# DLRM tower in raw Bass: completion signals of the first two MLP layers regrouped, and the gather queue's nops marked as not fusable

A Trainium2 kernel in raw Bass, reviewed for correctness before it was run.

## The reference

~~~python
import numpy as np
import jax
import jax.numpy as jnp
def _softmax(x, axis=-1):
    return jax.nn.softmax(x, axis=axis)
def _gelu(x):
    return jax.nn.gelu(x, approximate=True)
def _silu(x):
    return jax.nn.silu(x)
def _sigmoid(x):
    return jax.nn.sigmoid(x)
def _layernorm(x, axis=-1, eps=1e-05):
    m = jnp.mean(x, axis=axis, keepdims=True)
    v = jnp.var(x, axis=axis, keepdims=True)
    return (x - m) / jnp.sqrt(v + eps)
def _scatter_add(tgt, idx, src, axis=0):
    return tgt.at[idx].add(src)
def _segment_sum(src, seg, n):
    return jax.ops.segment_sum(src, seg, n)
kernel_name = 'mk_dlrm_tower_d1_rec_r8_55c258'
def setup_inputs(seed: int=0):
    np.random.seed(seed)
    _w = jnp.asarray
    def _rec_inputs():
        import jax
        import jax.numpy as jnp
        _tk = jax.random.key(seed)
        ids = jnp.stack([jax.random.randint(jax.random.fold_in(_tk, 200 + f), (2048,), 0, v, jnp.int32) for f, v in enumerate([12500, 1250, 1000, 12500, 1250, 1250, 1000, 125000, 1000, 1000, 12500, 1000, 1250, 1000, 12500, 1000, 1250, 1000, 12500, 1000, 1000, 12500, 12500, 12500, 1250, 1250])], axis=1)
        tbl_0 = 0.05 * jax.random.normal(jax.random.fold_in(_tk, 500 + 0), (12500, 128), jnp.float32)
        tbl_1 = 0.05 * jax.random.normal(jax.random.fold_in(_tk, 500 + 1), (1250, 128), jnp.float32)
        tbl_2 = 0.05 * jax.random.normal(jax.random.fold_in(_tk, 500 + 2), (1000, 128), jnp.float32)
        tbl_3 = 0.05 * jax.random.normal(jax.random.fold_in(_tk, 500 + 3), (12500, 128), jnp.float32)
        tbl_4 = 0.05 * jax.random.normal(jax.random.fold_in(_tk, 500 + 4), (1250, 128), jnp.float32)
        tbl_5 = 0.05 * jax.random.normal(jax.random.fold_in(_tk, 500 + 5), (1250, 128), jnp.float32)
        tbl_6 = 0.05 * jax.random.normal(jax.random.fold_in(_tk, 500 + 6), (1000, 128), jnp.float32)
        tbl_7 = 0.05 * jax.random.normal(jax.random.fold_in(_tk, 500 + 7), (125000, 128), jnp.float32)
        tbl_8 = 0.05 * jax.random.normal(jax.random.fold_in(_tk, 500 + 8), (1000, 128), jnp.float32)
        tbl_9 = 0.05 * jax.random.normal(jax.random.fold_in(_tk, 500 + 9), (1000, 128), jnp.float32)
        tbl_10 = 0.05 * jax.random.normal(jax.random.fold_in(_tk, 500 + 10), (12500, 128), jnp.float32)
        tbl_11 = 0.05 * jax.random.normal(jax.random.fold_in(_tk, 500 + 11), (1000, 128), jnp.float32)
        tbl_12 = 0.05 * jax.random.normal(jax.random.fold_in(_tk, 500 + 12), (1250, 128), jnp.float32)
        tbl_13 = 0.05 * jax.random.normal(jax.random.fold_in(_tk, 500 + 13), (1000, 128), jnp.float32)
        tbl_14 = 0.05 * jax.random.normal(jax.random.fold_in(_tk, 500 + 14), (12500, 128), jnp.float32)
        tbl_15 = 0.05 * jax.random.normal(jax.random.fold_in(_tk, 500 + 15), (1000, 128), jnp.float32)
        tbl_16 = 0.05 * jax.random.normal(jax.random.fold_in(_tk, 500 + 16), (1250, 128), jnp.float32)
        tbl_17 = 0.05 * jax.random.normal(jax.random.fold_in(_tk, 500 + 17), (1000, 128), jnp.float32)
        tbl_18 = 0.05 * jax.random.normal(jax.random.fold_in(_tk, 500 + 18), (12500, 128), jnp.float32)
        tbl_19 = 0.05 * jax.random.normal(jax.random.fold_in(_tk, 500 + 19), (1000, 128), jnp.float32)
        tbl_20 = 0.05 * jax.random.normal(jax.random.fold_in(_tk, 500 + 20), (1000, 128), jnp.float32)
        tbl_21 = 0.05 * jax.random.normal(jax.random.fold_in(_tk, 500 + 21), (12500, 128), jnp.float32)
        tbl_22 = 0.05 * jax.random.normal(jax.random.fold_in(_tk, 500 + 22), (12500, 128), jnp.float32)
        tbl_23 = 0.05 * jax.random.normal(jax.random.fold_in(_tk, 500 + 23), (12500, 128), jnp.float32)
        tbl_24 = 0.05 * jax.random.normal(jax.random.fold_in(_tk, 500 + 24), (1250, 128), jnp.float32)
        tbl_25 = 0.05 * jax.random.normal(jax.random.fold_in(_tk, 500 + 25), (1250, 128), jnp.float32)
        _rk = jax.random.fold_in(_tk, 7)
        r_dense_features = -0.000520686 + 1.00062 * jax.random.normal(jax.random.fold_in(_rk, 101), (2048, 128), jnp.float32)
        W_top1 = 0.0405887 * jax.random.normal(jax.random.fold_in(_tk, 801), (607, 512), jnp.float32)
        W_top2 = 0.0441942 * jax.random.normal(jax.random.fold_in(_tk, 802), (512, 256), jnp.float32)
        W_top3 = 0.0625 * jax.random.normal(jax.random.fold_in(_tk, 803), (256, 1), jnp.float32)
        b_top1 = jnp.zeros((512,), jnp.float32)
        b_top2 = jnp.zeros((256,), jnp.float32)
        return (r_dense_features, ids, tbl_0, tbl_1, tbl_2, tbl_3, tbl_4, tbl_5, tbl_6, tbl_7, tbl_8, tbl_9, tbl_10, tbl_11, tbl_12, tbl_13, tbl_14, tbl_15, tbl_16, tbl_17, tbl_18, tbl_19, tbl_20, tbl_21, tbl_22, tbl_23, tbl_24, tbl_25, W_top1, b_top1, W_top2, b_top2, W_top3)
    r_dense_features, ids, tbl_0, tbl_1, tbl_2, tbl_3, tbl_4, tbl_5, tbl_6, tbl_7, tbl_8, tbl_9, tbl_10, tbl_11, tbl_12, tbl_13, tbl_14, tbl_15, tbl_16, tbl_17, tbl_18, tbl_19, tbl_20, tbl_21, tbl_22, tbl_23, tbl_24, tbl_25, W_top1, b_top1, W_top2, b_top2, W_top3 = _rec_inputs()
    def _L0_rec_setup():
        import jax, jax.numpy as jnp
        import numpy as np
        NUM_SPARSE = 26
        EMBED_DIM = 128
        BATCH = 2048
        key = jax.random.key(seed)
        k1, k2 = jax.random.split(key)
        dense_features = jax.random.normal(k1, (BATCH, EMBED_DIM), dtype=jnp.float32)
        sparse_features = jax.random.normal(k2, (BATCH, NUM_SPARSE, EMBED_DIM), dtype=jnp.float32)
        return {'dense_features': dense_features, 'sparse_features': sparse_features}
    _L0_rec_all = _L0_rec_setup()
    _L0_rec_in = {k: v for k, v in _L0_rec_all.items() if k in ()}
    del _L0_rec_all
    return {'r_dense_features': r_dense_features, 'ids': ids, 'tbl_0': tbl_0, 'tbl_1': tbl_1, 'tbl_2': tbl_2, 'tbl_3': tbl_3, 'tbl_4': tbl_4, 'tbl_5': tbl_5, 'tbl_6': tbl_6, 'tbl_7': tbl_7, 'tbl_8': tbl_8, 'tbl_9': tbl_9, 'tbl_10': tbl_10, 'tbl_11': tbl_11, 'tbl_12': tbl_12, 'tbl_13': tbl_13, 'tbl_14': tbl_14, 'tbl_15': tbl_15, 'tbl_16': tbl_16, 'tbl_17': tbl_17, 'tbl_18': tbl_18, 'tbl_19': tbl_19, 'tbl_20': tbl_20, 'tbl_21': tbl_21, 'tbl_22': tbl_22, 'tbl_23': tbl_23, 'tbl_24': tbl_24, 'tbl_25': tbl_25, 'W_top1': W_top1, 'b_top1': b_top1, 'W_top2': W_top2, 'b_top2': b_top2, 'W_top3': W_top3}
def reference(r_dense_features, ids, tbl_0, tbl_1, tbl_2, tbl_3, tbl_4, tbl_5, tbl_6, tbl_7, tbl_8, tbl_9, tbl_10, tbl_11, tbl_12, tbl_13, tbl_14, tbl_15, tbl_16, tbl_17, tbl_18, tbl_19, tbl_20, tbl_21, tbl_22, tbl_23, tbl_24, tbl_25, W_top1, b_top1, W_top2, b_top2, W_top3):
    import jax
    import jax.numpy as jnp
    def _L0_rec_ref(dense_features, sparse_features):
        import jax, jax.numpy as jnp
        import numpy as np
        NUM_SPARSE = 26
        EMBED_DIM = 128
        BATCH = 2048
        F = NUM_SPARSE + 1
        combined = jnp.concatenate([dense_features[:, None, :], sparse_features], axis=1)
        interactions = jnp.einsum('bfd,bgd->bfg', combined, combined)
        iu, ju = jnp.triu_indices(F, k=1)
        interactions_flat = interactions[:, iu, ju]
        return jnp.concatenate([dense_features, interactions_flat], axis=1)
    e = jnp.stack([tbl_0[ids[:, 0]], tbl_1[ids[:, 1]], tbl_2[ids[:, 2]], tbl_3[ids[:, 3]], tbl_4[ids[:, 4]], tbl_5[ids[:, 5]], tbl_6[ids[:, 6]], tbl_7[ids[:, 7]], tbl_8[ids[:, 8]], tbl_9[ids[:, 9]], tbl_10[ids[:, 10]], tbl_11[ids[:, 11]], tbl_12[ids[:, 12]], tbl_13[ids[:, 13]], tbl_14[ids[:, 14]], tbl_15[ids[:, 15]], tbl_16[ids[:, 16]], tbl_17[ids[:, 17]], tbl_18[ids[:, 18]], tbl_19[ids[:, 19]], tbl_20[ids[:, 20]], tbl_21[ids[:, 21]], tbl_22[ids[:, 22]], tbl_23[ids[:, 23]], tbl_24[ids[:, 24]], tbl_25[ids[:, 25]]], axis=1)
    z = _L0_rec_ref(r_dense_features, e)
    z = z.reshape(z.shape[0], -1)
    h = jnp.concatenate([z, r_dense_features], axis=1)
    h = jnp.maximum(h @ W_top1 + b_top1, 0.0)
    h = jnp.maximum(h @ W_top2 + b_top2, 0.0)
    y = h @ W_top3
    return y
_drawn_inputs = setup_inputs
def setup_inputs(seed=0):
    import zlib
    import numpy as np
    out = dict(_drawn_inputs(seed))
    spreads = {'b_top1': (0.0, 0.1), 'b_top2': (0.0, 0.1)}
    factors = {}
    for name, (base, spread) in spreads.items():
        noise = np.random.default_rng([zlib.crc32(name.encode()), seed]).standard_normal(out[name].shape)
        drawn = base * np.exp(spread * noise) if base else spread * noise
        out[name] = jnp.asarray(drawn.astype(out[name].dtype))
    for name, factor in factors.items():
        out[name] = (out[name] * factor).astype(out[name].dtype)
    return out
~~~

## The kernel before

This version failed with a data race:

~~~text
PsumBankConflict: PSUM bank conflict (core 0): Activation READ(ps_1) and the earlier PE WRITE(ps_1) both use PSUM bank 4, partitions 0-31, and nothing orders them: the earlier instruction is PE instruction #289 and engine Activation is only synchronized with PE instructions through #270. Two engines may not access one 2048-byte PSUM bank within the same 32-partition quadrant at the same time, reads included and whether or not their bytes overlap (here partitions 0-127 on PE and 0-127 on Activation): the bank is one single-ported RAM per partition and the hardware does not arbitrate. On trn2 the NEFF runs to completion and NRT reports TRAINIUM_NC_ERROR_TYPE_PSUM_COLLISION (NRT_EXEC_COMPLETED_WITH_ERR, code 1004), a colliding read can return corrupted data and a colliding Activation or DVE write is mostly dropped; measured for every pairing of a PE write, an Activation read or write and a DVE read or write in one block, clean across quadrants and across banks. Order the two with a semaphore wait, or put them on different banks. (neuron-cc's scheduler fences such pairs, in a pass concourse does not run; Tile serializes the accesses to each PSUM bank.)
Prior Instruction I-975 :  PE Matmult out=[dt.float32@ps_1_set+256:[[1024, 128], [1, 256]]] in=[dt.float32r@pairs_hi_set+384:[[1792, 128], [448, 4], [1, 64]], dt.float32r@w1_hi_set+3200:[[4096, 128], [1, 128]]] start_tensor_calc=False stop_tensor_calc=False tile_size=(128, 128) tile_position=(0, 0) 
[cut]
~~~

~~~python
import concourse.bass as bass
from concourse import mybir
from contextlib import ExitStack
F32 = mybir.dt.float32
F32R = mybir.dt.float32r
I32 = mybir.dt.int32
ALU = mybir.AluOpType
ACT = mybir.ActivationFunctionType
P = 128
TABLES = 26
FEATS = TABLES + 1
SLOTS = 28
WIDE = 32
TILES = 16
BLOCKS = TILES // 2
QUAD = 4
QUADS = SLOTS // QUAD
GROUP = 4
BATCH = 4
BATCHES = P // (GROUP * BATCH)
COLS = SLOTS // GROUP
HALF = P // GROUP
H1, H2 = 512, 256
K1, K2 = H1 // P, H2 // P
N = 2 * P
def dlrm(nc, x, ids, tables, w_dense, w_pairs, b1, w2, b2, w3, y):
    x_v = x.rearrange("(p t) d -> p t d", t=TILES)
    ids_v = ids.rearrange("(p t) f -> p t f", t=TILES)
    ctx = ExitStack()
    with ctx:
        def sb(name, shape, dt=F32):
            return ctx.enter_context(nc.sbuf_tensor(name, shape, dt))
        def pb(name, shape):
            return ctx.enter_context(nc.psum_tensor(name, shape, F32))
        def sem(name):
            return ctx.enter_context(nc.semaphore(name))
        idx = [sb(f"idx{i}", [P, TABLES], I32) for i in range(2)]
        rows = [sb(f"rows{i}", [P, FEATS, P]) for i in range(2)]
        et_hi = [sb(f"et_hi{i}", [P, P, WIDE], F32R) for i in range(2)]
        et_lo = [sb(f"et_lo{i}", [P, P, WIDE], F32R) for i in range(2)]
        xt_hi = sb("xt_hi", [P, GROUP, 2, HALF], F32R)
        xt_lo = sb("xt_lo", [P, GROUP, 2, HALF], F32R)
        gram = sb("gram", [P, SLOTS, 2 * HALF])
        pairs = sb("pairs", [P, GROUP, COLS, 2 * HALF])
        pairs_hi = sb("pairs_hi", [P, GROUP, COLS, 2 * HALF], F32R)
        pairs_lo = sb("pairs_lo", [P, GROUP, COLS, 2 * HALF], F32R)
        h1 = sb("h1", [P, K1, N])
        h2 = sb("h2", [P, K2, 2, P])
        y_sb = sb("y_sb", [P, TILES])
        w1 = sb("w1", [P, COLS + 2, H1])
        w1_hi = sb("w1_hi", [P, COLS + 1, H1], F32R)
        w1_lo = sb("w1_lo", [P, COLS + 1, H1], F32R)
        w2_sb = sb("w2_sb", [P, K1, H2])
        w3_sb = sb("w3_sb", [P, K2])
        b1_sb = sb("b1_sb", [P, K1])
        b2_sb = sb("b2_sb", [P, K2])
        ident = sb("ident", [P, P])
        ps_t = [pb(f"ps_t{i}", [P, QUAD, P]) for i in range(2)]
        ps_g = [pb(f"ps_g{i}", [P, BATCH * GROUP * SLOTS + 64]) for i in range(2)]
        ps_1 = pb("ps_1", [P, K1, N])
        ps_2 = pb("ps_2", [P, K2, N])
        ps_y = pb("ps_y", [P, 512])
        weights_in = sem("weights_in")
        ident_ready = sem("ident_ready")
        zeros_ready = sem("zeros_ready")
        w1_steps = sem("w1_steps")
        idx_in = [sem(f"idx_in{i}") for i in range(2)]
        x_in = [sem(f"x_in{i}") for i in range(2)]
        gathered = [[sem(f"gathered{i}_{q}") for q in range(QUADS)] for i in range(2)]
        transposed = sem("transposed")
        hi_ready = sem("hi_ready")
        lo_ready = sem("lo_ready")
        gram_ready = sem("gram_ready")
        gram_dve = sem("gram_dve")
        gram_act = sem("gram_act")
        pairs_in = [sem(f"pairs_in{i}") for i in range(GROUP)]
        pairs_hi_ready = sem("pairs_hi_ready")
        pairs_lo_ready = sem("pairs_lo_ready")
        layer1 = sem("layer1")
        h1_ready = sem("h1_ready")
        layer2 = sem("layer2")
        h2_ready = sem("h2_ready")
        layer3 = sem("layer3")
        y_ready = sem("y_ready")
        y_out = sem("y_out")
        def quad(q):
            return range(QUAD * q, min(QUAD * q + QUAD, FEATS))
        def quad_slots(t, q):
            return t[:, :, QUAD * q:QUAD * q + len(quad(q))].rearrange("p b f -> p f b")
        def stationary(t, g):
            return t[:, GROUP * g:GROUP * (g + 1), :].rearrange("p b f -> p (b f)")
        def moving(t, g):
            return t[:, GROUP * g:GROUP * (g + 1), 0:SLOTS]
        def strip_out(par, m, i):
            s0 = HALF * par + BATCH * m
            return gram[32 * i:32 * i + 32, :, s0:s0 + BATCH].rearrange("p g s -> p s g")
        def strip_in(m, i):
            a = ps_g[m % 2][32 * i:32 * i + 32, 0:BATCH * GROUP * SLOTS]
            return a.rearrange("p (s c g) -> p s c g", s=BATCH, c=GROUP)[:, :, i, :]
        block = ctx.enter_context(nc.Block())
        @block.sync
        def _(sp):
            def load_tile(par, tile):
                sp.dma_start(idx[par][:, :], ids_v[:, bass.ds(tile, 1), :].rearrange("p t f -> p (t f)")).then_inc(idx_in[par], 16)
                sp.dma_start(rows[par][:, 0, :], x_v[:, bass.ds(tile, 1), :].rearrange("p t d -> p (t d)")).then_inc(x_in[par], 16)
            def move_pairs(n):
                for i in range(GROUP):
                    sp.wait_ge(gram_dve if i < 2 else gram_act, 2 * BATCHES * (n + 1))
                    for j in range(GROUP):
                        sp.dma_start(pairs[32 * j:32 * j + 32, i, :, :],
                                     gram[32 * i:32 * i + 32, COLS * j:COLS * (j + 1), :]).then_inc(pairs_in[i], 16)
            load_tile(0, 0)
            load_tile(1, 1)
            sp.dma_start(w1[:, 0:COLS, :], w_pairs).then_inc(weights_in, 16)
            sp.dma_start(w1[:, COLS:COLS + 2, :], w_dense).then_inc(weights_in, 16)
            sp.dma_start(w2_sb[:, :, :], w2.rearrange("(k p) n -> p k n", p=P)).then_inc(weights_in, 16)
            sp.dma_start(b1_sb[:, :], b1).then_inc(weights_in, 16)
            sp.dma_start(b2_sb[:, :], b2).then_inc(weights_in, 16)
            sp.dma_start(w3_sb[:, :], w3).then_inc(weights_in, 16)
            with sp.Fori(0, BLOCKS - 1) as n:
                for par in range(2):
                    sp.wait_ge(transposed, 2 * QUADS * n + QUADS * (par + 1))
                    load_tile(par, 2 * n + 2 + par)
                move_pairs(n)
            move_pairs(BLOCKS - 1)
            sp.wait_ge(y_ready, BLOCKS)
            sp.dma_start(y.rearrange("(p t) o -> p (t o)", t=TILES), y_sb[:, :]).then_inc(y_out, 16)
            sp.wait_ge(y_out, 16)
        @block.gpsimd
        def _(pool):
            pool.memset(ident[:, :], 0.0).then_inc(ident_ready, 1)
            pool.wait_ge(ident_ready, 1)
            pool.affine_select(out=ident[:, :], in_=ident[:, :], compare_op=ALU.not_equal, fill=1.0,
                               base=0, pattern=[[-1, P]], channel_multiplier=1).then_inc(ident_ready, 1)
            def gather_tile(par, uses, freed):
                pool.wait_ge(idx_in[par], 16 * uses)
                pool.nop()
                for q in range(QUADS):
                    if freed is not None:
                        pool.wait_ge(transposed, freed + q + 1)
                        pool.nop()
                    for f in quad(q):
                        if f:
                            pool.indirect_dma_start(
                                rows[par][:, f, :], None, tables[f - 1],
                                bass.IndirectOffsetOnAxis(idx[par][:, f - 1:f], 0)).then_inc(gathered[par][q], 16)
            for par in range(2):
                gather_tile(par, 1, None)
            with pool.Fori(0, BLOCKS - 1) as m:
                for par in range(2):
                    gather_tile(par, m + 2, 2 * QUADS * m + QUADS * par)
        @block.tensor
        def _(pe):
            pe.wait_ge(ident_ready, 2)
            pe.wait_ge(zeros_ready, 4)
            pe.wait_ge(w1_steps, 3)
            pe.wait_ge(weights_in, 6 * 16)
            with pe.Fori(0, BLOCKS) as n:
                for par in range(2):
                    for q in range(QUADS):
                        done = QUADS * par + q
                        if q == 0:
                            pe.wait_ge(x_in[par], 16 * (n + 1))
                        pe.wait_ge(gathered[par][q], 16 * (len(quad(q)) - (q == 0)) * (n + 1))
                        if done >= 2:
                            pe.wait_ge(lo_ready, 2 * QUADS * n + done - 1)
                        for f in quad(q):
                            last = nc.tensor.transpose(ps_t[done % 2][:, f % QUAD, :], rows[par][:, f, :], ident[:, :])
                        last.then_inc(transposed, 1)
                    pe.wait_ge(lo_ready, 2 * QUADS * n + QUADS * (par + 1))
                    for m in range(BATCHES):
                        done = BATCHES * par + m
                        if done >= 2:
                            pe.wait_ge(gram_dve, 2 * BATCHES * n + done - 1)
                            pe.wait_ge(gram_act, 2 * BATCHES * n + done - 1)
                        for s in range(BATCH):
                            g = BATCH * m + s
                            out = ps_g[done % 2][:, GROUP * SLOTS * s:GROUP * SLOTS * (s + 1)]
                            nc.tensor.matmul(out, stationary(et_hi[par], g), moving(et_hi[par], g), start=True, stop=False)
                            nc.tensor.matmul(out, stationary(et_hi[par], g), moving(et_lo[par], g), start=False, stop=False)
                            last = nc.tensor.matmul(out, stationary(et_lo[par], g), moving(et_hi[par], g), start=False, stop=True)
                        last.then_inc(gram_ready, 1)
                pe.wait_ge(pairs_lo_ready, GROUP * (n + 1))
                pe.wait_ge(h1_ready, K1 * n)
                for h in range(K1):
                    hc = slice(P * h, P * h + P)
                    for k in range(COLS + 1):
                        if k < COLS:
                            hi, lo = pairs_hi[:, :, k, :], pairs_lo[:, :, k, :]
                        else:
                            hi = xt_hi[:, :, :, :].rearrange("p i t s -> p (i t s)")
                            lo = xt_lo[:, :, :, :].rearrange("p i t s -> p (i t s)")
                        nc.tensor.matmul(ps_1[:, h, :], w1_hi[:, k, hc], hi, start=(k == 0), stop=False)
                        nc.tensor.matmul(ps_1[:, h, :], w1_hi[:, k, hc], lo, start=False, stop=False)
                        last = nc.tensor.matmul(ps_1[:, h, :], w1_lo[:, k, hc], hi, start=False, stop=(k == COLS))
                    last.then_inc(layer1, 1)
                pe.wait_ge(h1_ready, K1 * (n + 1))
                for h in range(K2):
                    for k in range(K1):
                        last = nc.tensor.matmul(ps_2[:, h, :], w2_sb[:, k, P * h:P * h + P], h1[:, k, :],
                                                start=(k == 0), stop=(k == K1 - 1))
                    last.then_inc(layer2, 1)
                pe.wait_ge(h2_ready, K2 * (n + 1))
                pe.wait_ge(y_ready, n)
                for t in range(2):
                    for k in range(K2):
                        last = nc.tensor.matmul(ps_y[:, t:t + 1], h2[:, k, t, :], w3_sb[:, k:k + 1], start=(k == 0), stop=(k == K2 - 1))
                last.then_inc(layer3, 1)
        @block.scalar
        def _(act):
            act.wait_ge(w1_steps, 1)
            nc.scalar.copy(w1_hi[:, :, :], w1[:, 0:COLS + 1, :]).then_inc(w1_steps, 1)
            with act.Fori(0, BLOCKS) as n:
                for par in range(2):
                    for q in range(QUADS):
                        act.wait_ge(transposed, 2 * QUADS * n + QUADS * par + q + 1)
                        bank = ps_t[(QUADS * par + q) % 2]
                        if q == 0:
                            nc.scalar.copy(xt_hi[:, :, par, :], bank[:, 0, :].rearrange("p (s i) -> p i s", i=GROUP))
                        nc.scalar.copy(quad_slots(et_hi[par], q), bank[:, 0:len(quad(q)), :]).then_inc(hi_ready, 1)
                    for m in range(BATCHES):
                        act.wait_ge(gram_ready, 2 * BATCHES * n + BATCHES * par + m + 1)
                        nc.scalar.copy(strip_out(par, m, 2), strip_in(m, 2))
                        nc.scalar.copy(strip_out(par, m, 3), strip_in(m, 3)).then_inc(gram_act, 1)
                for i in range(GROUP):
                    act.wait_ge(pairs_in[i], 16 * GROUP * (n + 1))
                    nc.scalar.copy(pairs_hi[:, i, :, :], pairs[:, i, :, :]).then_inc(pairs_hi_ready, 1)
                for h in range(K1):
                    act.wait_ge(layer1, K1 * n + h + 1)
                    nc.scalar.activation(h1[:, h, :], ps_1[:, h, :], ACT.Relu, bias=b1_sb[:, h:h + 1]).then_inc(h1_ready, 1)
        @block.vector
        def _(dve):
            for t in (et_hi, et_lo):
                for par in range(2):
                    nc.vector.memset(t[par][:, :, :].bitcast(F32), 0.0).then_inc(zeros_ready, 1)
            dve.wait_ge(weights_in, 6 * 16)
            nc.vector.tensor_tensor(w1[:, COLS, :], w1[:, COLS, :], w1[:, COLS + 1, :], ALU.add).then_inc(w1_steps, 1)
            dve.wait_ge(w1_steps, 2)
            nc.vector.tensor_tensor(w1_lo[:, :, :], w1[:, 0:COLS + 1, :], w1_hi[:, :, :].bitcast(F32), ALU.subtract).then_inc(w1_steps, 1)
            with dve.Fori(0, BLOCKS) as n:
                for par in range(2):
                    for q in range(QUADS):
                        dve.wait_ge(hi_ready, 2 * QUADS * n + QUADS * par + q + 1)
                        bank = ps_t[(QUADS * par + q) % 2]
                        if q == 0:
                            nc.vector.tensor_tensor(xt_lo[:, :, par, :], bank[:, 0, :].rearrange("p (s i) -> p i s", i=GROUP),
                                                    xt_hi[:, :, par, :].bitcast(F32), ALU.subtract)
                        nc.vector.tensor_tensor(quad_slots(et_lo[par], q), bank[:, 0:len(quad(q)), :],
                                                quad_slots(et_hi[par], q).bitcast(F32), ALU.subtract).then_inc(lo_ready, 1)
                    for m in range(BATCHES):
                        dve.wait_ge(gram_ready, 2 * BATCHES * n + BATCHES * par + m + 1)
                        nc.vector.tensor_copy(strip_out(par, m, 0), strip_in(m, 0))
                        nc.vector.tensor_copy(strip_out(par, m, 1), strip_in(m, 1)).then_inc(gram_dve, 1)
                for i in range(GROUP):
                    dve.wait_ge(pairs_hi_ready, GROUP * n + i + 1)
                    nc.vector.tensor_tensor(pairs_lo[:, i, :, :], pairs[:, i, :, :], pairs_hi[:, i, :, :].bitcast(F32),
                                            ALU.subtract).then_inc(pairs_lo_ready, 1)
                for h in range(K2):
                    dve.wait_ge(layer2, K2 * n + h + 1)
                    nc.vector.tensor_scalar(h2[:, h, :, :].rearrange("p t (s i) -> p i t s", i=GROUP), ps_2[:, h, :].rearrange("p (i t s) -> p i t s", i=GROUP, t=2), b2_sb[:, h:h + 1], 0.0, ALU.add, ALU.max).then_inc(h2_ready, 1)
                dve.wait_ge(layer3, n + 1)
                nc.vector.tensor_copy(y_sb[:, bass.ds(2 * n, 2)], ps_y[:, 0:2]).then_inc(y_ready, 1)
def kernel(**inputs):
    import numpy as np
    import concourse.bacc as bacc
    from concourse.bass_utils import run_bass_kernel_spmd
    nc = bacc.Bacc("TRN2", target_bir_lowering=False, num_devices=1)
    w_top1 = np.asarray(inputs["W_top1"])
    f, g = np.triu_indices(FEATS, k=1)
    w_pairs = np.zeros((P, COLS, H1), w_top1.dtype)
    w_pairs[32 * (g // COLS) + f, g % COLS] = w_top1[P:P + len(f)]
    arrays = {
        "x": inputs["r_dense_features"], "ids": inputs["ids"], "w_pairs": w_pairs,
        "w_dense": np.stack([w_top1[0:P], w_top1[P + len(f):]], axis=1),
        "b1": np.asarray(inputs["b_top1"]).reshape(K1, P).T, "w2": inputs["W_top2"],
        "b2": np.asarray(inputs["b_top2"]).reshape(K2, P).T,
        "w3": np.asarray(inputs["W_top3"]).reshape(K2, P).T,
    }
    arrays.update({f"tbl_{i}": inputs[f"tbl_{i}"] for i in range(TABLES)})
    arrays = {k: np.ascontiguousarray(v) for k, v in arrays.items()}
    ap = {k: nc.dram_tensor(k, v.shape, mybir.dt.from_np(v.dtype), kind="ExternalInput").ap() for k, v in arrays.items()}
    y = nc.dram_tensor("y", (TILES * P, 1), F32, kind="ExternalOutput").ap()
    dlrm(nc, ap["x"], ap["ids"], [ap[f"tbl_{i}"] for i in range(TABLES)], ap["w_dense"], ap["w_pairs"],
         ap["b1"], ap["w2"], ap["b2"], ap["w3"], y)
    return run_bass_kernel_spmd(nc, [arrays], core_ids=[0]).results[0]["y"]
~~~

## The change

The kernel gathers 26 embedding rows per sample, transposes them with the dense row, forms per-sample Gram matrices in split float32r, and feeds the pair products and the dense features through a three-layer MLP. The revision makes the PE signal layer 1 once per PSUM bank (two 256-column outputs) and layer 2 once for its single bank, so that ScalarE and VectorE read a bank only after the PE has finished writing it. The nops that follow the Pool waits are marked `nofuse=True`, so that they remain separate instructions ahead of the indirect DMAs.

~~~diff
--- before.py
+++ after.py
@@ -133,13 +133,13 @@
             pool.affine_select(out=ident[:, :], in_=ident[:, :], compare_op=ALU.not_equal, fill=1.0,
                                base=0, pattern=[[-1, P]], channel_multiplier=1).then_inc(ident_ready, 1)
             def gather_tile(par, uses, freed):
                 pool.wait_ge(idx_in[par], 16 * uses)
-                pool.nop()
+                pool.nop(nofuse=True)
                 for q in range(QUADS):
                     if freed is not None:
                         pool.wait_ge(transposed, freed + q + 1)
-                        pool.nop()
+                        pool.nop(nofuse=True)
                     for f in quad(q):
                         if f:
                             pool.indirect_dma_start(
                                 rows[par][:, f, :], None, tables[f - 1],
@@ -192,15 +192,16 @@
                             lo = xt_lo[:, :, :, :].rearrange("p i t s -> p (i t s)")
                         nc.tensor.matmul(ps_1[:, h, :], w1_hi[:, k, hc], hi, start=(k == 0), stop=False)
                         nc.tensor.matmul(ps_1[:, h, :], w1_hi[:, k, hc], lo, start=False, stop=False)
                         last = nc.tensor.matmul(ps_1[:, h, :], w1_lo[:, k, hc], hi, start=False, stop=(k == COLS))
-                    last.then_inc(layer1, 1)
+                    if h % 2:
+                        last.then_inc(layer1, 1)
                 pe.wait_ge(h1_ready, K1 * (n + 1))
                 for h in range(K2):
                     for k in range(K1):
                         last = nc.tensor.matmul(ps_2[:, h, :], w2_sb[:, k, P * h:P * h + P], h1[:, k, :],
                                                 start=(k == 0), stop=(k == K1 - 1))
-                    last.then_inc(layer2, 1)
+                last.then_inc(layer2, 1)
                 pe.wait_ge(h2_ready, K2 * (n + 1))
                 pe.wait_ge(y_ready, n)
                 for t in range(2):
                     for k in range(K2):
@@ -225,9 +226,10 @@
                 for i in range(GROUP):
                     act.wait_ge(pairs_in[i], 16 * GROUP * (n + 1))
                     nc.scalar.copy(pairs_hi[:, i, :, :], pairs[:, i, :, :]).then_inc(pairs_hi_ready, 1)
                 for h in range(K1):
-                    act.wait_ge(layer1, K1 * n + h + 1)
+                    if h % 2 == 0:
+                        act.wait_ge(layer1, K1 // 2 * n + h // 2 + 1)
                     nc.scalar.activation(h1[:, h, :], ps_1[:, h, :], ACT.Relu, bias=b1_sb[:, h:h + 1]).then_inc(h1_ready, 1)
         @block.vector
         def _(dve):
             for t in (et_hi, et_lo):
@@ -254,10 +256,10 @@
                 for i in range(GROUP):
                     dve.wait_ge(pairs_hi_ready, GROUP * n + i + 1)
                     nc.vector.tensor_tensor(pairs_lo[:, i, :, :], pairs[:, i, :, :], pairs_hi[:, i, :, :].bitcast(F32),
                                             ALU.subtract).then_inc(pairs_lo_ready, 1)
+                dve.wait_ge(layer2, n + 1)
                 for h in range(K2):
-                    dve.wait_ge(layer2, K2 * n + h + 1)
                     nc.vector.tensor_scalar(h2[:, h, :, :].rearrange("p t (s i) -> p i t s", i=GROUP), ps_2[:, h, :].rearrange("p (i t s) -> p i t s", i=GROUP, t=2), b2_sb[:, h:h + 1], 0.0, ALU.add, ALU.max).then_inc(h2_ready, 1)
                 dve.wait_ge(layer3, n + 1)
                 nc.vector.tensor_copy(y_sb[:, bass.ds(2 * n, 2)], ps_y[:, 0:2]).then_inc(y_ready, 1)
 def kernel(**inputs):
~~~

## The check

The check is the build for the chip, then a run in the instruction-level simulator with its race detector on. The run must end, and the outputs must be finite and agree with the reference within bounds. The ways it can end:

A. it passes
B. a data race: two accesses to the same memory (SBUF, PSUM or DRAM) that nothing orders, a PSUM bank conflict among them
C. a semaphore race: a wait that different increments can meet, or an increment or clear that is not ordered with a wait and can change what the wait sees
D. deadlock or hang: instructions wait on each other for ever, whether the build finds the cycle, the simulator stops, or the run times out
E. NaN or inf turns up in an output or on the way
F. wrong values: finite, but they differ from the reference by more than the check allows
G. a read of memory that was never written or still holds another tile's data, or an access out of bounds
H. the build refuses the kernel: no space, an operand or instruction that the hardware rules do not allow, or a check of the builder such as low-precision accumulation
I. the chip stops the program with an error

## The review, before the run

**ps_1, the bank that raced.** `ps_1` is [128, 4, 256] fp32, 4 KiB per partition. The tool message places its first half in bank 4, so h=0,1 fill bank 4 and h=2,3 fill bank 5.
- The PE now increments `layer1` only under `if h % 2`, twice per trip.
- ScalarE waits at h=0 for 2n+1 and at h=2 for 2n+2, from `K1 // 2 * n + h // 2 + 1`. Trip 0 waits for 1 and 2; trip 7 waits for 15 and 16; the total is 16.
- The h=1 and h=3 reads follow in ScalarE order under the same wait. While ScalarE reads bank 4 the PE writes only bank 5.
- The PE then stops at `pe.wait_ge(h1_ready, K1 * (n + 1))`, so the next trip cannot overwrite either bank early.

**ps_2.** [128, 2, 256] fp32 is exactly one bank. `last.then_inc(layer2, 1)` sits after both h groups, and VectorE waits for n+1 once. The PE waits `h2_ready >= 2(n+1)` before layer 3, which protects the next write. No `K2 * n` wait on `layer2` is left behind.

**Other banks.** Two `ps_t`, two `ps_g`, two banks of `ps_1`, `ps_2` and `ps_y` make eight.
- `ps_t`: ScalarE reads, then VectorE reads after `hi_ready`, then the PE reuses the bank after `lo_ready >= 14n+done-1`. For done=0,1 of a later trip, the par=1 wait for 14(n+1) in the previous trip covers it.
- `ps_g`: VectorE reads partitions 0-63 and ScalarE 64-127, which are different quadrants. The Trainium skill's PSUM page says such accesses to one bank do not collide. Reuse inside a trip waits on both `gram_dve` and `gram_act`. Across trips, `pairs_lo_ready` implies that both engines finished their strips.
- `ps_y`: guarded by `layer3` and by `pe.wait_ge(y_ready, n)`.
- Accumulation: each group sharing a bank finishes before the next `start=True`, so clearing written-bits costs no partial sum.

**Side effects of fewer layer1 increments.** ScalarE overwrites `pairs_hi` and `xt_hi` in trip n+1 after it has seen `layer1 = 2n+2`, which follows every layer-1 matmul. `pairs_lo` and `xt_lo` are rewritten by VectorE after `layer2`. `h1` is rewritten after a `layer1` increment that follows the previous layer 2 in PE order.

**DMA buffers.** `rows` is refilled after `transposed` covers its quad or tile. `idx` is refilled after all seven quads are transposed, hence after all gathers landed. `gram` is rewritten only after ScalarE waited on all four `pairs_in`; VectorE learns that through `pairs_hi_ready`. `pairs` is refilled after SP sees `gram_dve` of the next trip, past the last `pairs_lo`.

**Semaphores.** `gathered` gains 48 or 64 per tile, matching `len(quad(q)) - (q == 0)`; `pairs_in` gains 64 per trip. Each is waited on in full before its next DMAs start. `w1_steps` mixes two engines, but its steps form a chain of 1, 2, 3. No wait cycle appears: SP loads tiles 2..15 and moves pairs for trips 0..7, and Pool covers the same tiles.

**Layout and memory.** Columns stay in (i, t, s) order until `h2` restores (s, i). Pair (f, g) sits at partition 32·(g//7)+f, column g%7, as in `w_pairs`. Slots 27-31 are zeroed before use. SBUF comes to about 186 KB of the 208 KiB usable per partition that the skill's SBUF page gives.

**Numerics.** Three hi/lo products for the float32r stages and plain fp32 after them should track the reference closely.

**Least trust.** `pool.nop(nofuse=True)`: nothing shown confirms the keyword or its effect on the dynamic waits. It should only keep the wait on its own instruction ahead of the gathers, which preserves order. Code after layer 1 of trip 0 has also not been shown to run.

Chances: A 88%, B 4%, C 1%, D 2%, E 0.5%, F 1.5%, G 0.5%, H 2%, I 0.5%.
Forecast: A.

## The result

The version passed the check.

## Why

The earlier run decides the main point. Its message names a PE write to `ps_1_set+256` with weights at `w1_hi_set+3200`. The offset 256 is h=1, and 3200 = 6·512 + 128 is k=6 of h=1.

Counting only transposes and matmuls in trip 0 gives 54 transposes, 192 Gram matmuls and 24 matmuls for h=0, or 270. The first matmul of k=6 in h=1 is the 19th after that, which gives 289. Both numbers match the message. ScalarE had been released by the `layer1` increment on the last matmul of h=0, while the PE was filling h=1 in the same bank 4.

**ps_1 now.** One bank holds 512 fp32 values, so h=0,1 share bank 4 and h=2,3 share bank 5.
- `if h % 2:` puts the increment on the last matmul of each bank.
- `act.wait_ge(layer1, K1 // 2 * n + h // 2 + 1)` asks for 2n+1 and 2n+2, and the PE supplies exactly two per trip.
- The next writes to these banks come after `pe.wait_ge(h1_ready, K1 * (n + 1))`.

Three slips would break this (not run):
- With the increment on even h, the same race would return.
- With `K1 * n + h + 1` kept as the value, ScalarE in trip 0 would wait for 3 at h=2 when only 2 arrive. The PE, further on, waits for `h1_ready` at 4, so neither would move.
- With the wait only at h=0, the read of bank 5 would be unordered.

**ps_2 now.** Both h outputs fill one bank. The single `last.then_inc(layer2, 1)` after the loop and the single `dve.wait_ge(layer2, n + 1)` before both reads agree at one per trip. The old per-h signal had the same pattern as `ps_1`; the earlier run stopped before it could show there. With the old `K2 * n + h + 1` kept, VectorE would wait for 2 in trip 0 with 1 available, while the PE waits for `h2_ready` (not run).

**Fewer increments, same protection elsewhere.** `layer1` and `layer2` also keep operands from being overwritten early.
- ScalarE rewrites `xt_hi` and `pairs_hi` only after 2n+2, which is the last layer-1 matmul.
- VectorE rewrites `xt_lo` and `pairs_lo` after `layer2`, which follows layer 1 in PE order.
- `h1` is rewritten after a `layer1` increment of the next trip, which follows the previous layer 2 in PE order.

**Shared reads of ps_g.** VectorE takes partitions 0-63 and ScalarE 64-127. The tool message calls different quadrants clean. Reuse waits on `gram_dve` and `gram_act` inside a trip, and on `pairs_lo_ready` across trips.

**Values.** Each accumulation group in a shared bank ends before the next `start=True`, so no partial sum loses its written-bits. The passing run confirms layout and numerics within the bounds.

**Not settled.** The pass shows that `nofuse=True` is accepted. It does not show whether the plain `pool.nop()` would also have passed, since the two edits were not run apart. How close the outputs came to the bounds is not shown.

## On a chip

Nothing shown was run on a chip, so the silicon's float32r precision and the indirect gathers there remain open. For the two engines reading one `ps_g` bank at once, the Trainium skill's page "PSUM — Partial Sum Buffer" reports accesses to different quadrants of a bank measured clean on trn2, which supports that part of the code.

## The review in hindsight

The forecast was right. The deciding step was to map `ps_1` onto banks and count the signals: "Trip 0 waits for 1 and 2; trip 7 waits for 15 and 16; the total is 16." It then asked what else the removed increments had protected and closed `xt_hi`, `xt_lo`, `pairs_hi`, `pairs_lo` and `h1` one by one.

It also checked that `ps_2` had the same sharing and that no old wait value was left there.

The review noted that "Code after layer 1 of trip 0 has also not been shown to run" without counting out why the earlier run stopped in trip 0. The sum 54 + 192 + 24 = 270 would have shown it. It would also have shown that the stages before that point had run in the first trip without a reported conflict.

The doubt about `nofuse=True` was fair, because apart from the stated intent of the change no text shown describes the keyword. The run settled that it is accepted, not what it changes.

## What to carry to other kernels

When a PSUM tensor packs several outputs into one 2 KiB bank within the same 32-partition quadrant, order each read against the PE's writes to that bank, for example by signalling its reader once per bank, on the last matmul that writes it, or give the outputs separate banks; disjoint columns do not help. Either way, check that the next write to a bank waits until its reads are done. When increments are merged, recompute every wait value over all trips and look for old multipliers left behind. Then list the buffers whose reuse rested on the removed increments and find what orders them now.
